# A change to a kernel

A Trainium2 kernel in raw Bass for eight cores. Each change is traced through the code before it is run; then its result is given, and at the end why.

## The inputs

From the reference program:

~~~python
kernel_name = 'mk_seq_postln_d1_jaxref_2048_d365c6'
~~~

The reference program's inputs, by name, type and shape, before any split over the cores:

~~~text
L0_attn_u: float32 [4, 4096, 2048]
L0_attn_A_factors: float32 [8, 2, 2]
L0_attn_W_b_rank: float32 [2048, 64]
L0_attn_W_b_state: float32 [64, 256]
L0_attn_W_c_rank: float32 [256, 64]
L0_attn_W_c_model: float32 [64, 2048]
L0_attn_D_vec: float32 [2048]
L0_ffn_gate_w: float32 [8192, 2048]
L0_ffn_gate_b: float32 [8192]
L0_ffn_val_w: float32 [8192, 2048]
L0_ffn_val_b: float32 [8192]
L0_ffn_out_w: float32 [2048, 8192]
L0_ffn_out_b: float32 [2048]
~~~

## The kernel

This version passes the check below. Parts that the changes do not touch are left out, as marked.

~~~python
import contextlib
import numpy as np
import ml_dtypes
import concourse.bass as bass
import concourse.mybir as mybir
from concourse.bass_utils import run_bass_kernel_spmd
F32 = mybir.dt.float32
BF16 = mybir.dt.bfloat16
FP8 = mybir.dt.float8e4
I32 = mybir.dt.int32
BF = ml_dtypes.bfloat16
AF = mybir.ActivationFunctionType
ALU = mybir.AluOpType
AX = mybir.AxisListType
NCORE = 8
TOK = 2048
DM = 2048
HID = 8192
NT = 16
NK = 16
NH = 64
NJ = 2 * NH
NA = 28
NVA = 25
NG = 4
UT = 256
NU = TOK // UT
NAB = 4
INV_D = 1.0 / DM
INV_W = 1.0 / (DM * HID)
EPS = 1e-5
MAGIC = 12582912.0
NWS = 4
NWQ = 4
NOW = 4
NHS = 3
NHQ = 20
NZ = 6
(C_EPS, C_TG, C_TGI, C_TV, C_TVI, C_TO, C_TOI, C_ISV, C_TOTG, C_TOTV,
 C_TOTO, C_ISO) = range(12)
G_, V_ = 0, 1
JOBS = [(G_, i) for i in range(NA)]
# ... lines 43 to 46 left out
VORDER = [i for m, i in JOBS if m == V_]
VAL_AT = [[] for _ in range(NJ)]
for _q in range(NH):
    VAL_AT[_q * NVA // NH].append(_q)
OWS = NA
OWQ = OWS + 50
OW_AT = [[] for _ in range(NJ + 1)]
for _q in range(NH):
    OW_AT[OWS + _q * 50 // NH].append(_q)
    OW_AT[OWQ + _q * (NJ - 1 - OWQ) // NH].append(NH + _q)
C_GXI = 16
C_MH = 32
C_S2 = 48
C_SH = 64
C_T = 80
NCOL = 112
def build_program(debug=False):
    nc = bass.Bass("TRN2", target_bir_lowering=False,
                   dynamic_dma_scratch_size=4096)
    def dram_in(name, shape, dt=F32):
        return nc.dram_tensor(name, shape, dt, kind="ExternalInput").ap()
# ... lines 68 to 70 left out
    ow_h = dram_in("ow", [NH, 128, DM])
# ... lines 72 to 82 left out
    out_h = nc.dram_tensor("out", [TOK, DM], F32, kind="ExternalOutput").ap()
    scr_kind = "ExternalOutput" if debug else "Internal"
    x1_scr = nc.dram_tensor("x1_scr", [NT, 128, DM], F32, kind=scr_kind).ap()
    sg_scr = nc.dram_tensor("sg_scr", [NA, 128, TOK], F32, kind=scr_kind).ap()
    h_scr = nc.dram_tensor("h_scr", [NH, 128, TOK], F32, kind=scr_kind).ap()
    oq_scr = nc.dram_tensor("oq_scr", [4, 4, 128, 16, 512], FP8,
                            kind=scr_kind).ap()
    ctx = contextlib.ExitStack()
    def keep(name, shape, dt=F32):
        return ctx.enter_context(nc.sbuf_tensor(name, shape, dt))
    cols = keep("cols", [128, NCOL])
    idf = keep("idf_s", [128, 128])
    idb = keep("idb_s", [128, 128], BF16)
    ones = keep("ones", [128, 128])
    acc_w = [keep("acc_g", [128, NH]), keep("acc_v", [128, NH])]
    acc_o = keep("acc_o", [128, NH])
    gbc = keep("gbc", [128, NH])
    vbc = keep("vbc", [128, NH])
    a_bc = keep("a_bc", [64, 32])
    rs = keep("rs", [128, 2])
    zs = keep("zs", [128, 16])
    junk = [keep("junk%d" % i, [128, 2048], BF16) for i in range(2)]
    p12 = contextlib.ExitStack()
    def shared(name, shape, dt=F32):
        return p12.enter_context(nc.sbuf_tensor(name, shape, dt))
    X = shared("X", [128, NK, TOK], BF16)
    srow = shared("srow", [128, TOK])
    wst = [shared("wst%d" % i, [128, DM]) for i in range(NWS)]
    ph1 = contextlib.ExitStack()
    def first(name, shape, dt=F32):
        return ph1.enter_context(nc.sbuf_tensor(name, shape, dt))
    utb = [first("utb%d" % i, [128, 8, UT]) for i in range(4)]
# ... lines 115 to 127 left out
    def second(name, shape, dt=F32):
        return ph2.enter_context(nc.sbuf_tensor(name, shape, dt))
    wq = [second("wq%d" % i, [128, NK, 128], BF16) for i in range(NWQ)]
    oqb = [second("oqb%d" % i, [128, 4, 2, 512], FP8) for i in range(2)]
    sg = [second("sg%d" % i, [128, TOK]) for i in range(2)]
    hb = [second("hb%d" % i, [128, TOK]) for i in range(2)]
    hmax = second("hmax", [128, TOK])
    habs = second("habs", [128, TOK])
    os_ = [second("os%d" % i, [128, DM]) for i in range(2)]
    ph2.close()
    p12.close()
    def third(name, shape, dt=F32):
        return ctx.enter_context(nc.sbuf_tensor(name, shape, dt))
    hq = [third("hq%d" % i, [128, 4, 512], BF16) for i in range(NHQ)]
    owb = [third("owb%d" % i, [128, 16, 512], FP8) for i in range(NOW)]
    hs = [third("hs%d" % i, [128, 4, 512]) for i in range(NHS)]
    zb = [third("zb%d" % i, [128, DM]) for i in range(NZ)]
    shrow = third("shrow", [128, TOK])
    obb = third("obb", [128, DM])
    vst = [os_[0], os_[1], hb[0], hb[1]]
    wbs = x1b[0][0:64, 0:256]
    bf0 = x1b[0][0:64, 256:512]
# ... lines 150 to 153 left out
    pA = ctx.enter_context(nc.psum_tensor("pA", [128, 2048], F32))
    pB = ctx.enter_context(nc.psum_tensor("pB", [128, 2048], F32))
    pset = [pA, pB]
# ... lines 157 to 161 left out
    def sem(name):
        return ctx.enter_context(nc.semaphore(name))
    def sems(name, n):
        return [sem("%s%d" % (name, i)) for i in range(n)]
# ... lines 166 to 173 left out
    d_ow = sems("d_ow", NOW)
    d_hs = sems("d_hs", NHS)
    d_x1 = sems("d_x1", NZ)
# ... lines 177 to 179 left out
    st_oq = sems("st_oq", 2)
    st_out = sems("st_out", NZ)
# ... lines 182 to 201 left out
    v_toto = sem("v_toto")
    v_tho = sem("v_tho")
    v_oq = sem("v_oq")
    v_mh = sem("v_mh")
    v_bch = sem("v_bch")
    v_shrow = sem("v_shrow")
    v_hs = sem("v_hs")
    v_hq = sem("v_hq")
    v_z = sem("v_z")
    v_mean = sem("v_mean")
    v_out = sem("v_out")
    a_z = sem("a_z")
    a_rs = sem("a_rs")
# ... lines 215 to 221 left out
    a_zs = sem("a_zs")
# ... lines 223 to 234 left out
    p_shrow = sem("p_shrow")
    p_ch = sem("p_ch")
    def col(i, n=1):
        return cols[:, i:i + n]
    def w_src(j):
        return (gw_h if JOBS[j][0] == G_ else vw_h)[JOBS[j][1], :, :]
    def slot_count(i, n):
        return 16 * (i // n + 1)
    NPA = NH
    def sp(e):
# ... lines 245 to 254 left out
        def load_ut(b):
            if b >= 2:
                e.wait_ge(p_y, 2 * (b - 2) + 2)
            for q in range(2):
                i = b % 2 * 2 + q
                e.dma_start(utb[i][:, :, :].rearrange("p k t -> p (k t)"),
                            ut_h[b, q, :, :]).then_inc(d_ut[i], 16)
        def store_x1(s):
            e.wait_ge(v_x1, s + 1)
            e.dma_start(x1_scr[s, :, :], x1b[s % 2][:, :]
                        ).then_inc(st_x1[s % 2], 16)
        def load_pa(j):
            if j >= NWS:
                e.wait_ge(a_abs, j - NWS + 1)
            e.dma_start(wst[j % NWS][:, :], gw_h[(j + NWS) % NH, :, :]
                        ).then_inc(d_w[j % NWS], 16)
# ... lines 271 to 280 left out
        def load_w(j):
            e.wait_ge(v_wq, j - NWS + 1)
            e.dma_start(wst[j % NWS][:, :], w_src(j)
                        ).then_inc(d_w[j % NWS], 16)
        def load_os(n):
            if n >= 2:
                if n - 2 < NH:
                    e.wait_ge(a_oa, n - 1)
                else:
                    e.wait_ge(v_oq, n - 2 - NH + 1)
            e.dma_start(os_[n % 2][:, :], ow_h[n % NH, :, :]
                        ).then_inc(d_os[n % 2], 16)
        def store_oq(b):
            e.wait_ge(v_oq, 2 * b + 2)
            r = (b % 8) * 2
            e.dma_start(
                oq_scr[:, b // 8, :, r:r + 2, :].rearrange("n p k d -> p n (k d)"),
                oqb[b % 2][:, :, :, :].rearrange("p n k d -> p n (k d)")
            ).then_inc(st_oq[b % 2], 16)
        def store_h(v):
            e.wait_ge(v_h, v + 1)
            e.dma_start(h_scr[VORDER[v], :, :], hb[v % 2][:, :]
                        ).then_inc(st_h[v % 2], 16)
        def load_vs(q):
            if q >= 4:
                e.wait_ge(a_vabs, q - 3)
            e.dma_start(vst[q % 4][:, :], vw_h[q, :, :]
                        ).then_inc(d_vs[q % 4], 16)
        def store_sg(i):
            e.wait_ge(a_silu, i + 1)
            e.dma_start(sg_scr[i, :, :], sg[i % 2][:, :]
                        ).then_inc(st_sg[i % 2], 16)
        def load_sg(k):
            if k == 0:
                e.wait_ge(st_sg[0], 16 * (NA // 2))
                e.wait_ge(st_sg[1], 16 * (NA // 2))
            else:
                e.wait_ge(v_h, VORDER.index(k - 1) + 1)
            e.dma_start(sg[1][:, :], sg_scr[k, :, :]).then_inc(d_sg, 16)
        e.wait_ge(p_y, NT)
        e.wait_ge(v_xq, NT)
        e.wait_ge(p_xt, NT)
        for i in range(2):
            e.wait_ge(st_x1[i], 16 * (NT // 2))
        for q in VAL_AT[0]:
            load_vs(q)
# ... lines 327 to 329 left out
        for j in range(NJ):
# ... lines 331 to 343 left out
            if j >= NA and JOBS[j][0] == G_ and JOBS[j][1] < 2 * NA:
                load_sg(JOBS[j][1] - NA)
            for n in OW_AT[j - 1] if j else ():
                if n > NH and n % 2 == 1:
                    store_oq(oq_due)
                    oq_due += 1
        while oq_due < NH // 2:
            store_oq(oq_due)
            oq_due += 1
        store_h(NH - 1)
        def load_x1(g, t):
            n = 4 * g + t
            if n >= NZ:
                e.wait_ge(st_out[n % NZ], 16 * (n // NZ))
            e.dma_start(zb[n % NZ][:, :], x1_scr[n, :, :]
                        ).then_inc(d_x1[n % NZ], 16)
        def load_hs(q):
            if q >= NHS:
                e.wait_ge(v_hq, q - NHS + 1)
            g, c = q // 16, q % 16
            e.dma_start(hs[q % NHS][:, :, :],
                        h_scr[4 * c:4 * c + 4, :, g * 512:(g + 1) * 512]
                        .rearrange("k p t -> p k t")
                        ).then_inc(d_hs[q % NHS], 16)
        def load_ow(w):
            if w >= NOW:
                e.wait_ge(p_ch, 4 * (w - NOW) + 4)
            e.dma_start(owb[w % NOW][:, :, :], oq_scr[(w // 4) % 4, w % 4]
                        ).then_inc(d_ow[w % NOW], 16)
        def store_out(n):
            e.wait_ge(v_out, n + 1)
            e.dma_start(out_h[n * 128:(n + 1) * 128, :], zb[n % NZ][:, :]
                        ).then_inc(st_out[n % NZ], 16)
        e.wait_ge(p_job, NJ)
        for i in range(2):
            e.wait_ge(st_h[i], 16 * (NH // 2))
            e.wait_ge(st_oq[i], 16 * (NH // 4))
        for q in range(NHS):
            load_hs(q)
        for w in range(NOW):
            load_ow(w)
        e.wait_ge(p_shrow, 1)
        e.dma_start(obb[:, :], ob_h[:, :]).then_inc(d_ob, 16)
        for t in range(4):
            load_x1(0, t)
        for q in range(NHS, 16):
            load_hs(q)
        for g in range(NG):
            for n in range(4):
                if n == 0 and g >= 1:
                    for t in range(4):
                        store_out(4 * (g - 1) + t)
                if n == 1 and g >= 1:
                    for t in range(2, 4):
                        load_x1(g, t)
                if n == 2 and g + 1 < NG:
                    for t in range(2):
                        load_x1(g + 1, t)
                for e8 in range(8):
                    w = (g * 4 + n) * 4 + e8 // 2 + NOW
                    if e8 % 2 == 0 and w < NG * 4 * 4:
                        load_ow(w)
                    if g + 1 < NG:
                        if n == 2 and e8 >= 4:
                            load_hs((g + 1) * 16 + e8 - 4)
                        if n == 3:
                            for c in range(4 + e8 * 2, min(6 + e8 * 2, 16)):
                                load_hs((g + 1) * 16 + c)
        for t in range(4):
            store_out(4 * (NG - 1) + t)
        for i in range(NZ):
            e.wait_ge(st_out[i], 16 * len(range(i, NT, NZ)))
    def pe(e):
        def turn(s):
            e.wait_ge(v_xq, s + 1)
            if s >= 1:
                e.wait_ge(v_srow, s)
            if s % 2 == 1:
                e.wait_ge(v_t2, min((s + 1) // 2 + 2, NU))
            for k in range(NK):
                e.transpose(p_tr[:, k * 128:(k + 1) * 128],
                                 xq[s % 2][:, k * 128:(k + 1) * 128],
                                 idb[:, :])
            e.transpose(p_sr, gbx[s % 2][:, :], idf[:, :]
                        ).then_inc(p_xt, 1)
        def rank(b):
            if b >= 1:
                e.wait_ge(v_t2, b)
            for kt in range(NK):
                i = b % 2 * 2 + kt // 8
                if kt % 8 == 0:
                    e.wait_ge(d_ut[i], 16 * (b // 2 + 1))
                mm = e.matmul(p_t1[0:64, 0:UT],
                              wbr[:, kt * 64:(kt + 1) * 64],
                              utb[i][:, kt % 8, :],
                              start=(kt == 0), stop=(kt == NK - 1))
            mm.then_inc(p_t1s, 1)
        def state(b):
            e.wait_ge(v_t1, b + 1)
            if b >= 2:
                e.wait_ge(v_srow, 2 * b - 3)
            e.matmul(p_t2[0:64, 0:UT], gmat[:, :], t1b[b % 2][:, :],
                     start=True, stop=True).then_inc(p_t2s, 1)
        def model(s):
# ... lines 448 to 455 left out
            for c in range(4):
# ... lines 457 to 459 left out
                for k in range(4 * c, 4 * c + 4):
                    mm = e.matmul(p_y_[:, k * 128:(k + 1) * 128],
                                  utb[b % 2 * 2 + k // 8][:, k % 8, tok],
                                  dgm[:, k, :], start=False,
                                  stop=(k == 4 * c + 3))
            mm.then_inc(p_y, 1)
        e.wait_ge(d_wbr, 16)
        rank(0)
# ... lines 468 to 475 left out
        e.matmul(p_t2[0:64, 0:64], btT[:, 64:128], wcr[:, 64:128],
                 start=False, stop=True).then_inc(p_g, 1)
        e.wait_ge(v_g, 1)
        state(0)
# ... lines 480 to 495 left out
        for j in range(NJ):
# ... lines 497 to 512 left out
            elif j == 0:
                e.wait_ge(a_z, NT)
            else:
                e.wait_ge(v_srow, NT)
            for n in range(4):
                if j == 0:
                    e.wait_ge(v_xt, 4 * n + 4)
                for k in range(NK):
                    mm = e.matmul(ps[:, n * 512:(n + 1) * 512],
                                  wq[j % NWQ][:, k, :],
                                  X[:, k, n * 512:(n + 1) * 512],
                                  start=(k == 0), stop=(k == NK - 1))
            mm.then_inc(p_job, 1)
        e.wait_ge(v_max, NH)
        for s in range(NT):
            mm = e.transpose(pA[:, s * 128:(s + 1) * 128],
                             hmax[:, s * 128:(s + 1) * 128], idf[:, :])
        mm.then_inc(p_mt, 1)
        e.wait_ge(v_bch, 1)
        for s in range(NT):
            mm = e.transpose(pB[:, s * 128:(s + 1) * 128],
                             obb[:, s * 128:(s + 1) * 128], idf[:, :])
        mm.then_inc(p_shrow, 1)
        e.wait_ge(v_shrow, 1)
        for g in range(NG):
            for n in range(4):
                d = g * 4 + n
                ps = pset[d % 2]
                if d >= 2:
                    e.wait_ge(v_z, 4 * (d - 1))
                for c in range(16):
                    q = g * 16 + c
                    w = d * 4 + c // 4
                    if c % 4 == 0:
                        e.wait_ge(d_ow[w % NOW], slot_count(w, NOW))
                    if n == 0:
                        e.wait_ge(v_hq, q + 1)
                    for k in range(4):
                        kt = c * 4 + k
                        for t in range(4):
                            mm = e.matmul(
                                ps[:, t * 512:(t + 1) * 512],
                                hq[q % NHQ][:, k, t * 128:(t + 1) * 128],
                                owb[w % NOW][:, kt % 16, :],
                                start=(kt == 0), stop=(kt == NH - 1))
                    mm.then_inc(p_ch, 1)
    def dve(e):
        e.memset(col(C_EPS), float(EPS))
        e.memset(ones[:, :], 1.0)
        e.drain()
        e.engine_nop().then_inc(v_const, 1)
        e.wait_ge(d_setup, 9 * 16)
# ... lines 565 to 590 left out
        def take_t1(b):
            e.wait_ge(p_t1s, b + 1)
            e.tensor_copy(t1b[b % 2][:, :], p_t1[0:64, 0:UT]
                          ).then_inc(v_t1, 1)
        def take_t2(b):
            e.wait_ge(p_t2s, b + 1)
            e.tensor_copy(t2b[b % 2][:, :], p_t2[0:64, 0:UT]
                          ).then_inc(v_t2, 1)
        def mean_x(s):
            e.wait_ge(a_z, s + 1)
            e.tensor_single_scalar(col(C_T + s % 2), rs[:, s % 2:s % 2 + 1],
                                   -INV_D, ALU.mult).then_inc(v_sum, 1)
        def finish_x(s):
            nm, rc = col(C_T + s % 2), col(C_T + 6 + s % 2)
# ... lines 605 to 626 left out
            e.tensor_copy(gbx[s % 2][:, :], col(C_GXI + s)
                          .to_broadcast([128, 128])).then_inc(v_xq, 1)
        def put_xt(s):
            e.wait_ge(p_xt, s + 1)
            e.tensor_copy(X[:, :, s * 128:(s + 1) * 128],
                          p_tr.rearrange("p (k t) -> p k t", t=128)
                          ).then_inc(v_xt, 1)
            e.tensor_copy(srow[:, s * 128:(s + 1) * 128], p_sr
                          ).then_inc(v_srow, 1)
# ... lines 636 to 653 left out
        def threshold(base, total):
            e.tensor_scalar(col(base), total, INV_W, 1e-5, ALU.mult, ALU.max)
            e.drain()
            e.reciprocal(col(base + 1), col(base))
            e.drain()
# ... lines 659 to 664 left out
        def value_sums():
            e.wait_ge(a_vabs, NH)
            e.tensor_reduce(col(C_TOTV), acc_w[1][:, :], AX.X, ALU.add
                            ).then_inc(v_totv, 1)
            e.wait_ge(p_totv, 1)
            threshold(C_TV, pset[NVA % 2][:, 0:1])
            e.engine_nop().then_inc(v_thv, 1)
            e.tensor_single_scalar(vbc[:, :], vbc[:, :], col(C_TVI), ALU.mult)
        e.wait_ge(st_x1[1], 16 * (NT // 2))
        e.wait_ge(st_x1[0], 16 * (NT // 2))
        e.memset(hmax[:, :], 0.0)
        def clip_w(j):
            e.wait_ge(a_wq, j + 1)
            if j >= NWQ:
                e.wait_ge(p_job, j - NWQ + 1)
            e.tensor_scalar(wq[j % NWQ][:, :, :].rearrange("p k h -> p (k h)"),
                            wst[j % NWS][:, :].bitcast(I32), 1.0, -1.0,
                            ALU.min, ALU.max).then_inc(v_wq, 1)
        def clip_ow(c):
            n, b = NH + c, c // 2
            e.wait_ge(a_oq, c + 1)
            if c % 2 == 0 and b >= 2:
                e.wait_ge(st_oq[b % 2], 16 * (b // 2))
            e.tensor_scalar(oqb[b % 2][:, :, c % 2, :],
                            os_[n % 2][:, :].bitcast(I32)
                            .rearrange("p (n d) -> p n d", d=512), 1.0, -1.0,
                            ALU.min, ALU.max, saturate=False
                            ).then_inc(v_oq, 1)
        def out_w_sums():
            e.wait_ge(a_oa, NH)
            e.tensor_reduce(col(C_TOTO), acc_o[:, :], AX.X, ALU.add
                            ).then_inc(v_toto, 1)
            e.wait_ge(p_toto, 1)
            threshold(C_TO, pset[OWQ % 2][:, 0:1])
            e.engine_nop().then_inc(v_tho, 1)
        def take_max(v):
            e.wait_ge(a_habs, v + 1)
            e.tensor_tensor(hmax[:, :], hmax[:, :], habs[:, :], ALU.max
                            ).then_inc(v_max, 1)
# ... lines 704 to 706 left out
        for j in range(NJ):
# ... lines 708 to 717 left out
                for n in OW_AT[j - 1]:
                    if n >= NH:
                        clip_ow(n - NH)
            e.wait_ge(p_job, j + 1)
            ps = pset[j % 2]
            if mat == G_:
                b = i % 2 if i < NA else 0
                if 2 <= i < NA + 2:
                    e.wait_ge(st_sg[i % 2], 16 * (i // 2))
                e.tensor_tensor(sg[b][:, :], ps[:, :], srow[:, :],
                                ALU.mult).then_inc(v_ev, 1)
            else:
                h = hb[v % 2]
# ... lines 731 to 737 left out
                else:
                    gate = sg[0]
                    e.wait_ge(a_silu, i + 1)
                e.drain()
                e.scalar_tensor_tensor(h[:, :], h[:, :], vbc[:, i:i + 1],
                                       gate[:, :], ALU.add, ALU.mult
                                       ).then_inc(v_h, 1)
                v += 1
        for n in OW_AT[NJ - 1]:
            clip_ow(n - NH)
        take_max(NH - 1)
        e.wait_ge(p_mt, 1)
        mh, s2, sh = col(C_MH, NT), col(C_S2, NT), col(C_SH, NT)
        e.tensor_reduce(mh, pA[:, :].rearrange("p (s t) -> p s t", t=128),
                        AX.X, ALU.max).then_inc(v_mh, 1)
        e.drain()
        e.tensor_scalar(mh, mh, col(C_TV), 1e-5, ALU.mult, ALU.max)
        e.drain()
        e.tensor_single_scalar(s2, mh, 1.0 / 127.0, ALU.mult)
        e.drain()
# ... lines 758 to 760 left out
        e.tensor_single_scalar(s2, s2, col(C_TO), ALU.mult)
        e.drain()
        e.tensor_copy(obb[:, :].rearrange("p (s t) -> p s t", t=128),
                      cols[:, C_SH:C_SH + NT].unsqueeze(2)
                      .to_broadcast([128, NT, 128])).then_inc(v_bch, 1)
        e.wait_ge(p_shrow, 1)
        e.tensor_copy(shrow[:, :], pB[:, :]).then_inc(v_shrow, 1)
        e.drain()
        def round_h(q):
            g = q // 16
            e.wait_ge(d_hs[q % NHS], slot_count(q, NHS))
            e.tensor_tensor(hs[q % NHS][:, :, :], hs[q % NHS][:, :, :],
                            shrow[:, g * 512:(g + 1) * 512].unsqueeze(1)
                            .to_broadcast([128, 4, 512]), ALU.mult)
            if q >= NHQ:
                old = q - NHQ
                e.wait_ge(p_ch, ((old // 16) * 4 + 3) * 16 + old % 16 + 1)
            e.drain()
            e.tensor_scalar(hq[q % NHQ][:, :, :], hs[q % NHS][:, :, :],
                            MAGIC, MAGIC, ALU.add, ALU.subtract
                            ).then_inc(v_hq, 1)
        def take_z(g, n):
            d = g * 4 + n
            for t in range(4):
                s = 4 * g + t
                zt = zb[s % NZ]
                if t == 0:
                    e.wait_ge(p_ch, 16 * (d + 1))
                if n == 0:
                    e.wait_ge(g_x1, s + 1)
                e.scalar_tensor_tensor(
                    zt[:, n * 512:(n + 1) * 512],
                    pset[d % 2][:, t * 512:(t + 1) * 512], col(C_S2 + s),
                    zt[:, n * 512:(n + 1) * 512], ALU.mult, ALU.add,
                    accum_out=zs[:, t * 4 + n:t * 4 + n + 1]
                ).then_inc(v_z, 1)
        def norm(g):
            nm = col(C_T + 12, 4)
            e.drain()
            e.tensor_reduce(nm, zs[:, :].rearrange("p (t n) -> p t n", n=4),
                            AX.X, ALU.add)
            e.drain()
            e.tensor_single_scalar(nm, nm, -INV_D, ALU.mult
                                   ).then_inc(v_mean, 1)
            for t in range(4):
                s = 4 * g + t
                zt = zb[s % NZ]
                e.wait_ge(a_zs, s + 1)
                e.tensor_scalar(zt[:, :], zt[:, :], col(C_T + 12 + t),
                                col(C_T + 20 + t), ALU.add, ALU.mult
                                ).then_inc(v_out, 1)
        for q in range(16):
            round_h(q)
        for g in range(NG):
            for n in range(4):
                if g + 1 < NG:
                    if n == 2:
                        for c in range(4):
                            round_h((g + 1) * 16 + c)
                    if n == 3:
                        for c in range(4, 16):
                            round_h((g + 1) * 16 + c)
                take_z(g, n)
            norm(g)
    def act(e):
        def rstd(out, var):
            e.drain()
            e.activation(out, var, AF.Ln, bias=col(C_EPS), scale=INV_D)
            e.drain()
            return e.activation(out, out, AF.Exp, scale=-0.5)
        e.wait_ge(v_const, 1)
        def sum_gw(j):
            e.wait_ge(d_w[j % NWS], slot_count(j, NWS))
            if j >= 2:
                e.wait_ge(a_abs, j - 1)
            e.activation(junk[j % 2][:, :], wst[j % NWS][:, :], AF.Abs,
                         accum_out=acc_w[0][:, j:j + 1]).then_inc(a_abs, 1)
        for s in range(NT):
            sum_gw(NAB * s)
# ... lines 840 to 842 left out
            e.activation(ub[s % 2][:, :], p_y_[:, :], AF.Identity,
                         accum_out=rs[:, s % 2:s % 2 + 1]).then_inc(a_z, 1)
            for j in range(NAB * s + 1, NAB * s + NAB):
                sum_gw(j)
# ... lines 847 to 850 left out
            e.activation(junk[0][:, :], ub[s % 2][:, :], AF.Square,
                         bias=col(C_T + s % 2), accum_out=var)
            rstd(col(C_T + 6 + s % 2), var).then_inc(a_rs, 1)
        e.wait_ge(v_thg, 1)
        def round_w(j):
            inv = C_TGI if JOBS[j][0] == G_ else C_TVI
            if JOBS[j] == (V_, NA):
                e.wait_ge(v_thv, 1)
            e.wait_ge(d_w[j % NWS], slot_count(NPA + j - NWS, NWS))
            e.activation(wst[j % NWS][:, :].bitcast(I32), wst[j % NWS][:, :],
                         AF.Identity, scale=col(inv)).then_inc(a_wq, 1)
        def sum_ow(n):
            e.wait_ge(d_os[n % 2], slot_count(n, 2))
            if n < 2:
                e.wait_ge(a_vabs, NH)
            else:
                e.wait_ge(a_oa, n - 1)
            e.activation(junk[n % 2][:, :], os_[n % 2][:, :], AF.Abs,
                         accum_out=acc_o[:, n:n + 1]).then_inc(a_oa, 1)
        def round_ow(n):
            c = n - NH
            e.wait_ge(d_os[n % 2], slot_count(n, 2))
            if c == 0:
                e.wait_ge(v_tho, 1)
            e.activation(os_[n % 2][:, :].bitcast(I32), os_[n % 2][:, :],
                         AF.Identity, scale=col(C_TOI)).then_inc(a_oq, 1)
# ... lines 877 to 879 left out
        for j in range(NJ):
            if j + 3 < NJ:
                round_w(j + 3)
            for q in VAL_AT[j]:
                e.wait_ge(d_vs[q % 4], slot_count(q, 4))
                if q < 2:
                    e.wait_ge(a_abs, NPA)
                    e.wait_ge(a_rs, NT)
                else:
                    e.wait_ge(a_vabs, q - 1)
# ... lines 890 to 898 left out
            if mat == G_:
                b = i % 2 if i < NA else 0
                e.wait_ge(v_ev, j + 1)
                e.activation(sg[b][:, :], sg[b][:, :], AF.Silu,
                             bias=gbc[:, i:i + 1], scale=col(C_TG)
                             ).then_inc(a_silu, 1)
            else:
                e.wait_ge(v_h, v + 1)
                if v >= 1:
                    e.wait_ge(v_max, v)
                e.activation(habs[:, :], hb[v % 2][:, :], AF.Abs
                             ).then_inc(a_habs, 1)
                v += 1
        for g in range(NG):
            e.wait_ge(v_mean, g + 1)
            for t in range(4):
                s = 4 * g + t
                var = col(C_T + 16 + t)
                if s < 2:
                    e.wait_ge(v_oq, NH)
                else:
                    e.wait_ge(a_zs, s - 1)
                e.activation(junk[s % 2][:, :], zb[s % NZ][:, :], AF.Square,
                             bias=col(C_T + 12 + t), accum_out=var)
                rstd(col(C_T + 20 + t), var).then_inc(a_zs, 1)
    def pool(e):
        e.wait_ge(d_ob, 16)
        for s in range(NT):
            e.wait_ge(d_x1[s % NZ], slot_count(s, NZ))
            e.tensor_tensor(zb[s % NZ][:, :], zb[s % NZ][:, :], obb[:, :],
                            ALU.add).then_inc(g_x1, 1)
    with nc.Block() as block:
        @block.sync
        def _(eng):
            sp(eng)
        @block.tensor
        def _(eng):
            pe(eng)
        @block.vector
        def _(eng):
            dve(eng)
        @block.scalar
        def _(eng):
            act(eng)
        @block.gpsimd
        def _(eng):
            pool(eng)
    ctx.close()
    return nc
_NC_CACHE = None
def kernel(L0_attn_u, L0_attn_A_factors, L0_attn_W_b_rank, L0_attn_W_b_state,
# ... lines 950 to 953 left out
    def f32(x):
        return np.asarray(x, dtype=np.float32)
    def c(x):
        return np.ascontiguousarray(x)
    u = c(f32(L0_attn_u).reshape(-1, DM))
    def hid_tiles(w):
        return c(w.reshape(NH, 128, NK, 128).transpose(0, 3, 2, 1)
                 .reshape(NH, 128, DM))
    shared = dict(
        gw=hid_tiles(f32(L0_ffn_gate_w)),
        vw=hid_tiles(f32(L0_ffn_val_w)),
        ow=c(f32(L0_ffn_out_w).T).reshape(NH, 128, DM),
        gb=c(f32(L0_ffn_gate_b).reshape(NH, 128).T),
        vb=c(f32(L0_ffn_val_b).reshape(NH, 128).T),
# ... lines 968 to 980 left out
    if _NC_CACHE is None:
        _NC_CACHE = build_program()
# ... lines 983 to 987 left out
        in_maps.append(dict(ut=ut, **shared))
# ... lines 989 to 993 left out
~~~

## The check

Each version is built for the chip and then run in the instruction-level simulator with its race detector on. The run must end, and the outputs must be finite and agree with the reference within bounds. A version can fail by a data race, a semaphore race, a deadlock, NaN or inf, wrong values, a read of memory that it has not written, or a refusal by the build. The simulator fills memory that was never written with NaN and refuses most reads of bytes that still belong to an earlier tile. The race detector takes semaphore waits and drains, with what follows from them, as order. Queue order serves between TensorE's matmuls and transposes, except in the row-tile case below; on another engine it does not order a compute instruction's write after an earlier compute instruction's read, whatever the distance. It also counts as data races, when nothing orders them, two engines on one PSUM bank and 32-partition quadrant, reads included; two matmuls from different row tiles of one tiling mode into one bank and quadrant; and two Pool instructions in which different Q7 cores both read or both write the same 16 partitions, the cores being counted from each operand's start partition. A wait on an engine's compute instruction covers its earlier compute instructions. Most reads of SBUF or PSUM bytes last written under another tensor's name are refused, padding included.

## Change 1, to the kernel above

~~~diff
--- before.py
+++ after.py
@@ -6,6 +6,7 @@
 from concourse.bass_utils import run_bass_kernel_spmd
 F32 = mybir.dt.float32
 BF16 = mybir.dt.bfloat16
+F16 = mybir.dt.float16
 FP8 = mybir.dt.float8e4
 I32 = mybir.dt.int32
 BF = ml_dtypes.bfloat16
@@ -32,10 +33,9 @@
 MAGIC = 12582912.0
 NWS = 4
 NWQ = 4
-NOW = 4
+NOW = 3
 NHS = 3
-NHQ = 20
-NZ = 6
+NZ = 4
 (C_EPS, C_TG, C_TGI, C_TV, C_TVI, C_TO, C_TOI, C_ISV, C_TOTG, C_TOTV,
  C_TOTO, C_ISO) = range(12)
 G_, V_ = 0, 1
@@ -54,6 +54,43 @@
 for _q in range(NH):
     OW_AT[OWS + _q * 50 // NH].append(_q)
     OW_AT[OWQ + _q * (NJ - 1 - OWQ) // NH].append(NH + _q)
+B11, B21, T2, T1, T3, B22, T4, B12 = range(8)
+PRODUCTS = ["A11", "A12", "S2", "S1", "S3", "S4", "A22"]
+NPR = len(PRODUCTS)
+RAW = ("A11", "A12", "A21", "A22")
+FIRST = ([("A11", i) for i in range(8)] + [("A12", i) for i in range(8)])
+for _c in range(4):
+    FIRST += [("A21", 2 * _c), ("A21", 2 * _c + 1), ("A22", 2 * _c),
+              ("A22", 2 * _c + 1), ("S1", _c), ("S2", _c)]
+RAW8 = range(8)
+SUM4 = range(4)
+LATER = [[("A11", i) for i in RAW8], [("A12", i) for i in RAW8],
+         [("A21", i) for i in RAW8], [("A22", i) for i in RAW8],
+         [("S1", i) for i in SUM4] + [("S3", i) for i in SUM4],
+         [("S2", i) for i in SUM4], [("S4", i) for i in SUM4]]
+SLOTS = {}
+for _g in range(NG):
+    for _p in range(NPR):
+        SLOTS[_g, _p] = ([(_g + 1, q, i) for q, i in LATER[_p]]
+                         if _g + 1 < NG else [])
+SLOTS[0, 2] = [(0, "S3", i) for i in SUM4] + SLOTS[0, 0]
+SLOTS[0, 3] = [(0, "S4", i) for i in SUM4] + SLOTS[0, 1]
+SLOTS[0, 5] = SLOTS[0, 3][0:0] + [(1, "A22", i) for i in RAW8]
+SLOTS[0, 4] = [(1, "A21", i) for i in RAW8]
+SLOTS[0, 6] = [(1, q, i) for q in ("S1", "S3", "S2", "S4") for i in SUM4]
+SLOTS[0, 0], SLOTS[0, 1] = [], []
+STEPS = [(0, q, i) for q, i in FIRST]
+for _g in range(NG):
+    for _p in range(NPR):
+        STEPS += SLOTS[_g, _p]
+MADE = {step: n + 1 for n, step in enumerate(STEPS)}
+RAWS = [step for step in STEPS if step[1] in RAW]
+HOME = [dict(A11=0, A12=1, S2=2, S1=3, A21=4, S3=4, S4=5, A22=6, F=7)]
+for _g in range(1, NG):
+    _h = HOME[-1]
+    HOME.append(dict(A11=_h["F"], A12=_h["A11"], A21=_h["A12"], S3=_h["A12"],
+                     A22=_h["S2"], S1=_h["S1"], S2=_h["S3"], S4=_h["S4"],
+                     F=_h["A22"]))
 C_GXI = 16
 C_MH = 32
 C_S2 = 48
@@ -85,7 +122,7 @@
     x1_scr = nc.dram_tensor("x1_scr", [NT, 128, DM], F32, kind=scr_kind).ap()
     sg_scr = nc.dram_tensor("sg_scr", [NA, 128, TOK], F32, kind=scr_kind).ap()
     h_scr = nc.dram_tensor("h_scr", [NH, 128, TOK], F32, kind=scr_kind).ap()
-    oq_scr = nc.dram_tensor("oq_scr", [4, 4, 128, 16, 512], FP8,
+    oq_scr = nc.dram_tensor("oq_scr", [NPR, 4, 128, 8, 1024], FP8,
                             kind=scr_kind).ap()
     ctx = contextlib.ExitStack()
     def keep(name, shape, dt=F32):
@@ -101,13 +138,14 @@
     a_bc = keep("a_bc", [64, 32])
     rs = keep("rs", [128, 2])
     zs = keep("zs", [128, 16])
-    junk = [keep("junk%d" % i, [128, 2048], BF16) for i in range(2)]
+    junk0 = keep("junk0", [128, 2048], BF16)
     p12 = contextlib.ExitStack()
     def shared(name, shape, dt=F32):
         return p12.enter_context(nc.sbuf_tensor(name, shape, dt))
     X = shared("X", [128, NK, TOK], BF16)
     srow = shared("srow", [128, TOK])
     wst = [shared("wst%d" % i, [128, DM]) for i in range(NWS)]
+    junk = [junk0, shared("junk1", [128, 2048], BF16)]
     ph1 = contextlib.ExitStack()
     def first(name, shape, dt=F32):
         return ph1.enter_context(nc.sbuf_tensor(name, shape, dt))
@@ -128,7 +166,7 @@
     def second(name, shape, dt=F32):
         return ph2.enter_context(nc.sbuf_tensor(name, shape, dt))
     wq = [second("wq%d" % i, [128, NK, 128], BF16) for i in range(NWQ)]
-    oqb = [second("oqb%d" % i, [128, 4, 2, 512], FP8) for i in range(2)]
+    oqb = [second("oqb%d" % i, [128, 8, 1024], FP8) for i in range(2)]
     sg = [second("sg%d" % i, [128, TOK]) for i in range(2)]
     hb = [second("hb%d" % i, [128, TOK]) for i in range(2)]
     hmax = second("hmax", [128, TOK])
@@ -138,9 +176,9 @@
     p12.close()
     def third(name, shape, dt=F32):
         return ctx.enter_context(nc.sbuf_tensor(name, shape, dt))
-    hq = [third("hq%d" % i, [128, 4, 512], BF16) for i in range(NHQ)]
-    owb = [third("owb%d" % i, [128, 16, 512], FP8) for i in range(NOW)]
-    hs = [third("hs%d" % i, [128, 4, 512]) for i in range(NHS)]
+    hq = [third("hq%d" % i, [128, 32, 256], F16) for i in range(8)]
+    owb = [third("owb%d" % i, [128, 8, 1024], FP8) for i in range(NOW)]
+    hs = [third("hs%d" % i, [128, 4, 256]) for i in range(NHS)]
     zb = [third("zb%d" % i, [128, DM]) for i in range(NZ)]
     shrow = third("shrow", [128, TOK])
     obb = third("obb", [128, DM])
@@ -202,6 +240,7 @@
     v_toto = sem("v_toto")
     v_tho = sem("v_tho")
     v_oq = sem("v_oq")
+    v_ot = sem("v_ot")
     v_mh = sem("v_mh")
     v_bch = sem("v_bch")
     v_shrow = sem("v_shrow")
@@ -238,6 +277,8 @@
         return cols[:, i:i + n]
     def w_src(j):
         return (gw_h if JOBS[j][0] == G_ else vw_h)[JOBS[j][1], :, :]
+    def ow_row(c):
+        return c // 2 + 32 * (c % 2)
     def slot_count(i, n):
         return 16 * (i // n + 1)
     NPA = NH
@@ -288,15 +329,14 @@
                     e.wait_ge(a_oa, n - 1)
                 else:
                     e.wait_ge(v_oq, n - 2 - NH + 1)
-            e.dma_start(os_[n % 2][:, :], ow_h[n % NH, :, :]
+            row = n if n < NH else ow_row(n - NH)
+            e.dma_start(os_[n % 2][:, :], ow_h[row, :, :]
                         ).then_inc(d_os[n % 2], 16)
         def store_oq(b):
-            e.wait_ge(v_oq, 2 * b + 2)
-            r = (b % 8) * 2
+            e.wait_ge(v_ot, b + 1)
             e.dma_start(
-                oq_scr[:, b // 8, :, r:r + 2, :].rearrange("n p k d -> p n (k d)"),
-                oqb[b % 2][:, :, :, :].rearrange("p n k d -> p n (k d)")
-            ).then_inc(st_oq[b % 2], 16)
+                oq_scr[:, b // 8, :, b % 8, :].rearrange("q p d -> p q d"),
+                oqb[b % 2][:, 0:NPR, :]).then_inc(st_oq[b % 2], 16)
         def store_h(v):
             e.wait_ge(v_h, v + 1)
             e.dma_start(h_scr[VORDER[v], :, :], hb[v % 2][:, :]
@@ -351,66 +391,71 @@
             store_oq(oq_due)
             oq_due += 1
         store_h(NH - 1)
-        def load_x1(g, t):
-            n = 4 * g + t
-            if n >= NZ:
-                e.wait_ge(st_out[n % NZ], 16 * (n // NZ))
-            e.dma_start(zb[n % NZ][:, :], x1_scr[n, :, :]
-                        ).then_inc(d_x1[n % NZ], 16)
-        def load_hs(q):
-            if q >= NHS:
-                e.wait_ge(v_hq, q - NHS + 1)
-            g, c = q // 16, q % 16
-            e.dma_start(hs[q % NHS][:, :, :],
-                        h_scr[4 * c:4 * c + 4, :, g * 512:(g + 1) * 512]
+        def load_x1(s):
+            if s >= NZ:
+                e.wait_ge(st_out[s % NZ], 16 * (s // NZ))
+            e.dma_start(zb[s % NZ][:, :], x1_scr[s, :, :]
+                        ).then_inc(d_x1[s % NZ], 16)
+        def load_hs(r):
+            g, quad, i = RAWS[r]
+            if r >= NHS:
+                e.wait_ge(v_hq, MADE[RAWS[r - NHS]])
+            k = 32 * (quad[2] == "2") + 4 * i
+            t = 512 * g + 256 * (quad[1] == "2")
+            e.dma_start(hs[r % NHS][:, :, :],
+                        h_scr[k:k + 4, :, t:t + 256]
                         .rearrange("k p t -> p k t")
-                        ).then_inc(d_hs[q % NHS], 16)
+                        ).then_inc(d_hs[r % NHS], 16)
         def load_ow(w):
             if w >= NOW:
-                e.wait_ge(p_ch, 4 * (w - NOW) + 4)
-            e.dma_start(owb[w % NOW][:, :, :], oq_scr[(w // 4) % 4, w % 4]
+                e.wait_ge(p_ch, w - NOW + 1)
+            e.dma_start(owb[w % NOW][:, :, :], oq_scr[w // 4 % NPR, w % 4]
                         ).then_inc(d_ow[w % NOW], 16)
-        def store_out(n):
-            e.wait_ge(v_out, n + 1)
-            e.dma_start(out_h[n * 128:(n + 1) * 128, :], zb[n % NZ][:, :]
-                        ).then_inc(st_out[n % NZ], 16)
+        def store_out(s):
+            e.wait_ge(v_out, s + 1)
+            e.dma_start(out_h[s * 128:(s + 1) * 128, :], zb[s % NZ][:, :]
+                        ).then_inc(st_out[s % NZ], 16)
         e.wait_ge(p_job, NJ)
         for i in range(2):
             e.wait_ge(st_h[i], 16 * (NH // 2))
             e.wait_ge(st_oq[i], 16 * (NH // 4))
-        for q in range(NHS):
-            load_hs(q)
+        due = 0
+        while due < NHS:
+            load_hs(due)
+            due += 1
         for w in range(NOW):
             load_ow(w)
         e.wait_ge(p_shrow, 1)
         e.dma_start(obb[:, :], ob_h[:, :]).then_inc(d_ob, 16)
-        for t in range(4):
-            load_x1(0, t)
-        for q in range(NHS, 16):
-            load_hs(q)
+        for s in range(4):
+            load_x1(s)
+        ow_due = NOW
+        while due < 32:
+            load_hs(due)
+            due += 1
+            if due >= 16 and due % 4 == 0 and due < 32:
+                load_ow(ow_due)
+                ow_due += 1
         for g in range(NG):
-            for n in range(4):
-                if n == 0 and g >= 1:
-                    for t in range(4):
-                        store_out(4 * (g - 1) + t)
-                if n == 1 and g >= 1:
-                    for t in range(2, 4):
-                        load_x1(g, t)
-                if n == 2 and g + 1 < NG:
-                    for t in range(2):
-                        load_x1(g + 1, t)
-                for e8 in range(8):
-                    w = (g * 4 + n) * 4 + e8 // 2 + NOW
-                    if e8 % 2 == 0 and w < NG * 4 * 4:
+            for p in range(NPR):
+                raw = [x for x in SLOTS[g, p] if x[1] in RAW]
+                for c in range(4):
+                    for _ in raw[2 * c:2 * c + 2]:
+                        load_hs(due)
+                        due += 1
+                    w = (g * NPR + p) * 4 + c + NOW
+                    if ow_due <= w < NG * NPR * 4:
                         load_ow(w)
-                    if g + 1 < NG:
-                        if n == 2 and e8 >= 4:
-                            load_hs((g + 1) * 16 + e8 - 4)
-                        if n == 3:
-                            for c in range(4 + e8 * 2, min(6 + e8 * 2, 16)):
-                                load_hs((g + 1) * 16 + c)
-        for t in range(4):
-            store_out(4 * (NG - 1) + t)
+                    if p == 6 and c >= 2:
+                        store_out(4 * g + c - 2)
+                    if p == 0 and c >= 2 and g >= 1:
+                        load_x1(4 * g + c - 2)
+                    if p == 1 and c < 2 and g >= 1:
+                        store_out(4 * g - 2 + c)
+                    if p == 1 and c >= 2 and g >= 1:
+                        load_x1(4 * g + c)
+        for s in range(NT - 2, NT):
+            store_out(s)
         for i in range(NZ):
             e.wait_ge(st_out[i], 16 * len(range(i, NT, NZ)))
     def pe(e):
@@ -535,26 +580,31 @@
         mm.then_inc(p_shrow, 1)
         e.wait_ge(v_shrow, 1)
         for g in range(NG):
-            for n in range(4):
-                d = g * 4 + n
+            for p, quad in enumerate(PRODUCTS):
+                d = g * NPR + p
                 ps = pset[d % 2]
                 if d >= 2:
-                    e.wait_ge(v_z, 4 * (d - 1))
-                for c in range(16):
-                    q = g * 16 + c
-                    w = d * 4 + c // 4
-                    if c % 4 == 0:
-                        e.wait_ge(d_ow[w % NOW], slot_count(w, NOW))
-                    if n == 0:
-                        e.wait_ge(v_hq, q + 1)
-                    for k in range(4):
-                        kt = c * 4 + k
-                        for t in range(4):
-                            mm = e.matmul(
-                                ps[:, t * 512:(t + 1) * 512],
-                                hq[q % NHQ][:, k, t * 128:(t + 1) * 128],
-                                owb[w % NOW][:, kt % 16, :],
-                                start=(kt == 0), stop=(kt == NH - 1))
+                    e.wait_ge(v_z, d - 1)
+                fresh = quad in ("A11", "A12", "S1")
+                a = hq[HOME[g][quad]]
+                for c in range(4):
+                    w = d * 4 + c
+                    e.wait_ge(d_ow[w % NOW], slot_count(w, NOW))
+                    if quad in RAW:
+                        e.wait_ge(v_hq, MADE[g, quad, 2 * c + 1])
+                    else:
+                        e.wait_ge(v_hq, MADE[g, quad, c])
+                    for k in range(8):
+                        for t in range(2):
+                            for n in range(2):
+                                at = t * 1024 + n * 512
+                                mm = e.matmul(
+                                    ps[:, at:at + 512],
+                                    a[:, 8 * c + k, t * 128:(t + 1) * 128],
+                                    owb[w % NOW][:, k, n * 512:(n + 1) * 512],
+                                    start=fresh and c == 0 and k == 0,
+                                    stop=c == 3 and k == 7,
+                                    skip_group_check=not fresh)
                     mm.then_inc(p_ch, 1)
     def dve(e):
         e.memset(col(C_EPS), float(EPS))
@@ -685,11 +735,24 @@
             e.wait_ge(a_oq, c + 1)
             if c % 2 == 0 and b >= 2:
                 e.wait_ge(st_oq[b % 2], 16 * (b // 2))
-            e.tensor_scalar(oqb[b % 2][:, :, c % 2, :],
+            slots = slice(0, 8, 7) if c % 2 == 0 else slice(1, 6, 4)
+            e.tensor_scalar(oqb[b % 2][:, slots, :],
                             os_[n % 2][:, :].bitcast(I32)
-                            .rearrange("p (n d) -> p n d", d=512), 1.0, -1.0,
+                            .rearrange("p (n d) -> p n d", d=1024), 1.0, -1.0,
                             ALU.min, ALU.max, saturate=False
                             ).then_inc(v_oq, 1)
+        def combine_ow(b):
+            def minus(out, x, y):
+                return e.tensor_tensor(
+                    oqb[b % 2][:, out, :], oqb[b % 2][:, x, :],
+                    oqb[b % 2][:, y, :], ALU.subtract, saturate=False)
+            e.drain()
+            minus(T1, B12, B11)
+            minus(T3, B22, B12)
+            e.drain()
+            minus(T2, B22, T1)
+            e.drain()
+            minus(T4, B21, T2).then_inc(v_ot, 1)
         def out_w_sums():
             e.wait_ge(a_oa, NH)
             e.tensor_reduce(col(C_TOTO), acc_o[:, :], AX.X, ALU.add
@@ -718,6 +781,8 @@
                 for n in OW_AT[j - 1]:
                     if n >= NH:
                         clip_ow(n - NH)
+                        if n % 2 == 1:
+                            combine_ow((n - NH) // 2)
             e.wait_ge(p_job, j + 1)
             ps = pset[j % 2]
             if mat == G_:
@@ -745,6 +810,8 @@
                 v += 1
         for n in OW_AT[NJ - 1]:
             clip_ow(n - NH)
+            if n % 2 == 1:
+                combine_ow((n - NH) // 2)
         take_max(NH - 1)
         e.wait_ge(p_mt, 1)
         mh, s2, sh = col(C_MH, NT), col(C_S2, NT), col(C_SH, NT)
@@ -766,62 +833,87 @@
         e.wait_ge(p_shrow, 1)
         e.tensor_copy(shrow[:, :], pB[:, :]).then_inc(v_shrow, 1)
         e.drain()
-        def round_h(q):
-            g = q // 16
-            e.wait_ge(d_hs[q % NHS], slot_count(q, NHS))
-            e.tensor_tensor(hs[q % NHS][:, :, :], hs[q % NHS][:, :, :],
-                            shrow[:, g * 512:(g + 1) * 512].unsqueeze(1)
-                            .to_broadcast([128, 4, 512]), ALU.mult)
-            if q >= NHQ:
-                old = q - NHQ
-                e.wait_ge(p_ch, ((old // 16) * 4 + 3) * 16 + old % 16 + 1)
-            e.drain()
-            e.tensor_scalar(hq[q % NHQ][:, :, :], hs[q % NHS][:, :, :],
-                            MAGIC, MAGIC, ALU.add, ALU.subtract
-                            ).then_inc(v_hq, 1)
-        def take_z(g, n):
-            d = g * 4 + n
-            for t in range(4):
-                s = 4 * g + t
-                zt = zb[s % NZ]
-                if t == 0:
-                    e.wait_ge(p_ch, 16 * (d + 1))
-                if n == 0:
+        def make(step):
+            g, quad, i = step
+            at = HOME[g]
+            if quad in RAW:
+                r = RAWS.index(step)
+                t = 512 * g + 256 * (quad[1] == "2")
+                x = hs[r % NHS][:, :, :]
+                e.wait_ge(d_hs[r % NHS], slot_count(r, NHS))
+                e.tensor_tensor(x, x, shrow[:, t:t + 256].unsqueeze(1)
+                                .to_broadcast([128, 4, 256]), ALU.mult)
+                e.drain()
+                e.tensor_scalar(hq[at[quad]][:, 4 * i:4 * i + 4, :], x,
+                                MAGIC, MAGIC, ALU.add, ALU.subtract
+                                ).then_inc(v_hq, 1)
+            else:
+                one, other, op = {"S1": ("A21", "A22", ALU.add),
+                                  "S2": ("S1", "A11", ALU.subtract),
+                                  "S3": ("A11", "A21", ALU.subtract),
+                                  "S4": ("A12", "S2", ALU.subtract)}[quad]
+                k = slice(8 * i, 8 * i + 8)
+                e.drain()
+                e.tensor_tensor(hq[at[quad]][:, k, :], hq[at[one]][:, k, :],
+                                hq[at[other]][:, k, :], op
+                                ).then_inc(v_hq, 1)
+        TARGET = [(0, 0), (0, 0), (0, 1), (1, 1), (1, 1), (0, 1), (1, 0)]
+        def take_z(g, p):
+            half, dh = TARGET[p]
+            d = g * NPR + p
+            e.drain()
+            e.wait_ge(p_ch, 4 * (d + 1))
+            for t in range(2):
+                s = 4 * g + 2 * half + t
+                if p in (0, 3):
                     e.wait_ge(g_x1, s + 1)
-                e.scalar_tensor_tensor(
-                    zt[:, n * 512:(n + 1) * 512],
-                    pset[d % 2][:, t * 512:(t + 1) * 512], col(C_S2 + s),
-                    zt[:, n * 512:(n + 1) * 512], ALU.mult, ALU.add,
-                    accum_out=zs[:, t * 4 + n:t * 4 + n + 1]
-                ).then_inc(v_z, 1)
-        def norm(g):
-            nm = col(C_T + 12, 4)
-            e.drain()
-            e.tensor_reduce(nm, zs[:, :].rearrange("p (t n) -> p t n", n=4),
+                z = zb[s % NZ][:, dh * 1024:(dh + 1) * 1024]
+                n = g % 2 * 8 + (2 * half + t) * 2 + dh
+                op = e.scalar_tensor_tensor(
+                    z, pset[d % 2][:, t * 1024:(t + 1) * 1024],
+                    col(C_S2 + s), z, ALU.mult, ALU.add,
+                    accum_out=zs[:, n:n + 1])
+            op.then_inc(v_z, 1)
+        def mean_z(g, half):
+            nm = col(C_T + 12 + 2 * half, 2)
+            n = g % 2 * 8 + half * 4
+            e.drain()
+            e.tensor_reduce(nm, zs[:, n:n + 4]
+                            .rearrange("p (t n) -> p t n", n=2),
                             AX.X, ALU.add)
             e.drain()
             e.tensor_single_scalar(nm, nm, -INV_D, ALU.mult
                                    ).then_inc(v_mean, 1)
-            for t in range(4):
+        def norm(g, half):
+            for t in range(2 * half, 2 * half + 2):
                 s = 4 * g + t
                 zt = zb[s % NZ]
                 e.wait_ge(a_zs, s + 1)
                 e.tensor_scalar(zt[:, :], zt[:, :], col(C_T + 12 + t),
                                 col(C_T + 20 + t), ALU.add, ALU.mult
                                 ).then_inc(v_out, 1)
-        for q in range(16):
-            round_h(q)
+        for n, step in enumerate(STEPS[:len(FIRST)]):
+            make(step)
+            if n == len(FIRST) - 13:
+                take_z(0, 0)
         for g in range(NG):
-            for n in range(4):
-                if g + 1 < NG:
-                    if n == 2:
-                        for c in range(4):
-                            round_h((g + 1) * 16 + c)
-                    if n == 3:
-                        for c in range(4, 16):
-                            round_h((g + 1) * 16 + c)
-                take_z(g, n)
-            norm(g)
+            for p in range(NPR):
+                if p >= 1 and (g, p) != (0, 1):
+                    take_z(g, p - 1)
+                if p == 0 and g >= 1:
+                    take_z(g - 1, 6)
+                    mean_z(g - 1, 1)
+                if p == 6:
+                    mean_z(g, 0)
+                for step in SLOTS[g, p]:
+                    make(step)
+                if p == 0 and g >= 1:
+                    norm(g - 1, 1)
+                if p == 6:
+                    norm(g, 0)
+        take_z(NG - 1, 6)
+        mean_z(NG - 1, 1)
+        norm(NG - 1, 1)
     def act(e):
         def rstd(out, var):
             e.drain()
@@ -909,18 +1001,18 @@
                 e.activation(habs[:, :], hb[v % 2][:, :], AF.Abs
                              ).then_inc(a_habs, 1)
                 v += 1
-        for g in range(NG):
-            e.wait_ge(v_mean, g + 1)
-            for t in range(4):
-                s = 4 * g + t
-                var = col(C_T + 16 + t)
-                if s < 2:
-                    e.wait_ge(v_oq, NH)
-                else:
-                    e.wait_ge(a_zs, s - 1)
-                e.activation(junk[s % 2][:, :], zb[s % NZ][:, :], AF.Square,
-                             bias=col(C_T + 12 + t), accum_out=var)
-                rstd(col(C_T + 20 + t), var).then_inc(a_zs, 1)
+        for s in range(NT):
+            t = s % 4
+            if s % 2 == 0:
+                e.wait_ge(v_mean, s // 2 + 1)
+            var = col(C_T + 16 + t)
+            if s < 1:
+                e.wait_ge(v_oq, NH)
+            else:
+                e.wait_ge(a_zs, s)
+            e.activation(junk0[:, :], zb[s % NZ][:, :], AF.Square,
+                         bias=col(C_T + 12 + t), accum_out=var)
+            rstd(col(C_T + 20 + t), var).then_inc(a_zs, 1)
     def pool(e):
         e.wait_ge(d_ob, 16)
         for s in range(NT):
~~~

### Trace

1. The diff in order.
- Constants: `F16`, `NOW` 4→3, `NZ` 6→4, `NHQ` gone; tables `PRODUCTS`, `SLOTS`, `STEPS`, `MADE`, `RAWS`, `HOME`.
- DRAM and SBUF: `oq_scr` gets 7 products; `junk1` moves to the shared region; `oqb` doubles; `hq`, `owb`, `hs` are reshaped.
- Semaphore: `v_ot`.
- sp: `load_os` row order, `store_oq`, and the last phase's loads and stores.
- PE: seven products per group, accumulating across products in `pset[d % 2]`.
- DVE: strided `clip_ow`, `combine_ow`, `make`, `take_z`, `mean_z`, `norm`.
- ACT: the last loop uses `junk0` alone.

2. Algebra. `ow_row(2b)` = b and `ow_row(2b+1)` = 32+b. `slice(0, 8, 7)` is slots 0 and 7 (B11, B12); `slice(1, 6, 4)` is 1 and 5 (B21, B22). The T's are B12−B11, B22−B12, B22−T1 and B21−T2. With p0 = A11·B11, p2 adds S2·T2 on the same set, p4 adds S3·T3, p6 adds A22·T4; the other set holds A12·B21, then a fresh S1·T1, then S4·B22. `TARGET` sums to C11 = p0+p1, C12 = p2+p5, C22 = p3+p4, C21 = p6. This is Winograd's form with the right signs. T reaches ±4 and S4 at most 508, exact in fp8 and fp16; sums stay below 2^24.

3. Space, in bytes per partition. Kept: 448+512+256+512+768+512+128+8+64+4096 = 7304. Third: 131072+24576+12288+32768+8192+8192 = 217088, total 224392. Second: 7304 + 110592 + 98304 = 216200. With `dynamic_dma_scratch_size=4096`, 229376−4096 = 225280 leaves at most 888; padding `rs` to 32 costs 24. The Trainium skill gives 224 KiB active; that this argument sets the reserve is read from its name, and the old total of 216200 already exceeds 208 KiB. It fits, narrowly.

4. Does an early load land on a live tensor? New addresses: `oqb` 134280–150664, `sg` to 167048, `hb` to 183432, `hmax` to 191624, `habs` to 199816, `os_` to 216200. `owb` takes 138376–162952, `hs` 162952–175240 and `zb` 175240–208008. The first `owb` and `hs` loads follow `st_h` and `st_oq` in full, so `oqb` and `sg` are finished, but `hs[1]` and `hs[2]` cover `hb[0]`, which ACT's Abs of v=62 reads. Only `take_max(NH - 1)` stands after the job loop, so `take_max(62)`, in left-out lines, must precede the last `v_h`, and it waits `a_habs`. `zb` covers `hb[1]`, `hmax` and `habs`, but is loaded after `p_shrow`, hence after `v_bch` and the last `take_max`. `junk1` lies under `hq[6]`; its last ACT write precedes `a_oq`, which the clips awaited.

5. `combine_ow`. A drain follows both clips; T1 and T3 are independent; drains separate T2 and T4. `store_oq(b)` waits `v_ot` b+1 and the clip of b+2 waits `st_oq`. The store writes `[:, b // 8, :, b % 8, :]` for all 7 slots, b = 0..31, so every byte of `oq_scr` is written. `OW_AT` ends at index 126 (78 + 48), inside the loop's reach.

6. Overwriting `hq`. Group 1's A12 goes to `hq[0]` in slot (0,3): PE's p0 was awaited by `take_z(0, 0)`, DVE's S3 read it in slot (0,2), and `make` drains before the write. A21 into `hq[1]` in (0,4): `take_z(0, 1)` ran at p=2, S4 at p=3. A22 into `hq[2]` in (0,5): p2 was taken at p=3. In (0,6), S1→3, S3→1 in place after S1 read A21, S2→4, S4→5: products 3, 4, 5 are already taken. Group 2: A11→6 after `take_z(0, 6)`; A12→7 after `take_z(1, 0)`; A21→0, A22→4, S1→3, S2→1, S4→5 each follow the take of the product that read that home. Group 3 repeats the pattern by role.

7. PSUM. Could p2 add before p0 is read? PE waits `v_z` ≥ d−1, meaning product d−2 has been taken. Starts occur once per bank on fresh products (4 banks, offsets 0, 512, 1024, 1536); later products set no start, and the PSUM page says a matmul without `first_mm` adds where the bit is set, which the fresh product left so. At g=1, d=7 begins on `pB`, fresh, after d=5 was taken. DVE reads one set while PE writes the other, so no bank is shared.

8. Does sp deadlock? After three `owb` loads, w=3..6 issue at `due` 16, 20, 24, 28, waiting `p_ch` 1..4. `take_z(0, 0)` after step 27 needs w=3 and A11, available by `due` 16. Then (0,1) c=0 loads w=7 after `p_ch` 5. In general, at (g,p,c) the load waits for chunk 4d+c+1, which needs the take of d−2, whose raw loads were issued earlier. S4(0) precedes the raws in slot (0,3) and is ready for d=5. For `hs`, r=32 waits the make of raw 29; list order equals `make` order, and each slot has at most 8 raws, two per c.

9. `zb` with four slots. s=4g and 4g+1 are stored at (g,6), reloaded at (g+1,0); the other two are stored at (g+1,1) c<2 and reloaded at c≥2. `take_z(g, 0)` runs at DVE's p=1 and waits `g_x1` for its half; `take_z(g, 3)` waits for the other. `store_out` at (g,6) waits `norm(g, 0)`, which needs `take_z(g, 5)` and no later sp work. The final `st_out` wait is 64 per slot. No cycle forms.

10. Statistics. Half 0 is complete after p5 and half 1 after p6. `zs` columns are rewritten by the later product with the sum of the final z; drains order the rewrites and the reduction. The mean columns are rewritten only after the previous `norm` waited `a_zs`, which ended ACT's read. `v_mean` counts 1..8 match s//2+1. `junk0` is reused only after `a_zs` reaches s; for s=0, `v_oq` NH covers ACT's earlier writes.

11. Weighing. Operands remain legal in memory and engine; fp16 by fp8 replaces bf16 by fp8. The riskiest new access is DVE rewriting `hq` homes that PE and DVE read, closed by `e.wait_ge(p_ch, 4 * (d + 1))` in `take_z` and the drains in `make`. Residual doubt sits on the narrow SBUF margin and builder acceptance of `skip_group_check` and `saturate=False`. The forecast is a pass.

Verdict before the run: it passes the check (chance of passing: 83 in 100).

### Result

The version passed the check. It also gave the right result on a Trainium2 chip.

## Why change 1 passed

A near version failed with a data race:

~~~text
RaceCondition: Single-core race (core 0)
READ(zb0) without proper synchronization with prior op WRITE(zb0) which is DVE instruction #1217, but this READ is only synchronized with DVE instructions through #1214.
Prior Instruction I-17549 : DVE TensorScalarPtr out=[dt.float32@zb0_set:[[2048, 128], [1, 1024]], dt.float32@zs_set+8:[[16, 128], [1, 1]]] in=[dt.float32@pB_set:[[2048, 128], [1, 1024]], dt.float32@cols_set+60:[[112, 128], [1, 1]], dt.float32@zb0_set:[[2048, 128], [1, 1024]]] op0=AluOpType.mult reverse0=False op1=AluOpType.add reverse1=False apply_transpose=False is_tensor_scalar_addr=False is_scalar_tensor_tensor=True is_tensor_tensor_scan=False negate_second_output=False 
[cut]
~~~

From that version to this one:

~~~diff
--- before.py
+++ after.py
@@ -862,4 +862,5 @@
             half, dh = TARGET[p]
             d = g * NPR + p
+            e.drain()
             e.wait_ge(p_ch, 4 * (d + 1))
             for t in range(2):
~~~

The easiest break is between two evacuations of one quarter of a group. `TARGET` begins `(0, 0), (0, 0)`, so products 0 and 1 both add into the same half of `zb`, and the second reads what the first wrote. In groups 0 to 2, `make` steps with their own `e.drain()` run between them. In group 3 every `SLOTS[g, p]` is empty, so `take_z(3, 1)` follows `take_z(3, 0)` on DVE directly.

`e.wait_ge(p_ch, 4 * (d + 1))` does not order them: before product 22 PE's wait on the evacuations is `v_z` 21, which `take_z(2, 6)` supplies, and its `v_hq` and `d_ow` waits reach no later DVE work. The line that keeps it right is the `e.drain()` at the head of `take_z`, the one line by which the near version differs.

The message fits. `cols_set+60` is `C_S2` 48 plus s = 12, `zs_set+8` is column 8, and `pB` is the set of d = 21: DVE #1217 is `take_z(3, 0)` with t = 0. The cut message does not name the reader; by the code it is `take_z(3, 1)` with t = 0, the only later read of those columns of `zb0` ahead of the drain in `mean_z(3, 0)`. "Through #1214" likely marks the `v_mean` increment of `mean_z(2, 1)`, ahead of the two `norm(2, 1)` writes. The check takes semaphore waits and drains as order and names queue order as serving between TensorE instructions; the Trainium skill's VectorE page agrees that the automatic flush does not make a same-engine read after write safe.

The trace in hindsight. The forecast was right, but no step tested the place where the near version broke. Step 10 comes nearest: "drains order the rewrites and the reduction" speaks of `zs` and leaves the repeated read of `zb` unstated. Step 11 names the `hq` rewrites as riskiest and credits "the drains in `make`", yet group 3 has no `make` at all; the drain in `take_z` is what acts there. Steps 6 to 9 close the slot reuse, PSUM and deadlock questions soundly. Recounted, no conclusion is false, but two statements are loose. Step 9's "`take_z(g, 0)` runs at DVE's p=1" holds for groups 1 to 3 only, since `take_z(0, 0)` runs among the first `make` steps, as step 8 says. Step 4's list of what `zb` covers leaves out `os_[0]`, which lies under `zb[3]` and is last read by a clip before `v_bch`. Step 4 rests on left-out lines for `take_max(62)`, and step 3 on a guess at what `dynamic_dma_scratch_size` reserves. The result settles the narrow SBUF margin and the builder's acceptance of `skip_group_check` and `saturate=False`.

To carry over. When a change splits an accumulation into several read-modify-write passes on VectorE over one SBUF tile, look for a drain or wait between successive passes in the last group too, where the interleaved work that supplied drains has run out.
